# Buffer-reuse handshakes in the first attention loop and the final MLP loop moved to dedicated credit semaphores

A Trainium2 kernel in raw Bass, reviewed for correctness before it was run.

## The reference

~~~python
import numpy as np
import jax
import jax.numpy as jnp
def _softmax(x, axis=-1):
    return jax.nn.softmax(x, axis=axis)
def _gelu(x):
    return jax.nn.gelu(x, approximate=True)
def _silu(x):
    return jax.nn.silu(x)
def _sigmoid(x):
    return jax.nn.sigmoid(x)
def _layernorm(x, axis=-1, eps=1e-05):
    m = jnp.mean(x, axis=axis, keepdims=True)
    v = jnp.var(x, axis=axis, keepdims=True)
    return (x - m) / jnp.sqrt(v + eps)
def _scatter_add(tgt, idx, src, axis=0):
    return tgt.at[idx].add(src)
def _segment_sum(src, seg, n):
    return jax.ops.segment_sum(src, seg, n)
kernel_name = 'mk_vit_tower_d2_tok_img256_r4_c4d653'
def setup_inputs(seed: int=0):
    np.random.seed(seed)
    _w = jnp.asarray
    def _rec_inputs():
        import jax
        import jax.numpy as jnp
        _rk = jax.random.key(seed)
        x = -7.10856e-05 + 0.999911 * jax.random.normal(jax.random.fold_in(_rk, 1), (128, 1, 64, 64), jnp.float32)
        return x
    x = _rec_inputs()
    def _L0_tok_setup():
        import jax, jax.numpy as jnp
        import numpy as np
        INV_SQRT2 = 0.7071067811865476
        def haar_dwt2(x):
            lo = (x[..., ::2] + x[..., 1::2]) * INV_SQRT2
            hi = (x[..., ::2] - x[..., 1::2]) * INV_SQRT2
            cA = (lo[..., ::2, :] + lo[..., 1::2, :]) * INV_SQRT2
            cH = (lo[..., ::2, :] - lo[..., 1::2, :]) * INV_SQRT2
            cV = (hi[..., ::2, :] + hi[..., 1::2, :]) * INV_SQRT2
            cD = (hi[..., ::2, :] - hi[..., 1::2, :]) * INV_SQRT2
            return (cA, (cH, cV, cD))
        def wavedec2_maps(x, levels):
            a = x
            details = []
            for _ in range(levels):
                a, d = haar_dwt2(a)
                details.append(d)
            maps = [a]
            for d in reversed(details):
                maps.extend(d)
            return maps
        key = jax.random.key(seed)
        k1, k2 = jax.random.split(key)
        B, H, W_img = (64, 256, 256)
        x = jax.random.normal(k1, (B, 1, H, W_img), dtype=jnp.float32)
        n_maps = 1 + 3 * 2
        W = jax.random.normal(k2, (n_maps, 64), dtype=jnp.float32) * (1.0 / np.sqrt(n_maps))
        b = jnp.zeros((64,), dtype=jnp.float32)
        return {'x': x, 'W': W, 'b': b}
    _L0_tok_all = _L0_tok_setup()
    _L0_tok_in = {k: v for k, v in _L0_tok_all.items() if k in ('W', 'b')}
    del _L0_tok_all
    def _L0_attn_setup():
        import jax, jax.numpy as jnp
        import numpy as np
        import math
        N, HW, D = (8, 4096, 64)
        HEADS = 8
        key = jax.random.key(seed)
        ks = jax.random.split(key, 9)
        s = 1.0 / math.sqrt(D)
        return {'x': jax.random.normal(ks[0], (N, HW, D), jnp.float32), 'Wk': jax.random.normal(ks[1], (D, D), jnp.float32) * s, 'bk': jax.random.normal(ks[2], (D,), jnp.float32) * 0.01, 'Wq': jax.random.normal(ks[3], (D, D), jnp.float32) * s, 'bq': jax.random.normal(ks[4], (D,), jnp.float32) * 0.01, 'Wv': jax.random.normal(ks[5], (D, D), jnp.float32) * s, 'bv': jax.random.normal(ks[6], (D,), jnp.float32) * 0.01, 'Wr': jax.random.normal(ks[7], (D, D), jnp.float32) * s, 'br': jax.random.normal(ks[8], (D,), jnp.float32) * 0.01}
    _L0_attn_all = _L0_attn_setup()
    _L0_attn_in = {k: v for k, v in _L0_attn_all.items() if k in ('Wk', 'bk', 'Wq', 'bq', 'Wv', 'bv', 'Wr', 'br')}
    del _L0_attn_all
    def _L0_ffn_setup():
        import jax, jax.numpy as jnp
        import numpy as np
        D_MODEL = 64
        N_EXPERTS = 16
        HIDDEN = 128
        SCALE = 0.02
        key = jax.random.key(seed)
        ks = jax.random.split(key, 5)
        x = jax.random.normal(ks[0], (4, 2048, D_MODEL), dtype=jnp.float32)
        gate_w = jax.random.normal(ks[1], (D_MODEL, N_EXPERTS), dtype=jnp.float32) * SCALE
        gate_b = jnp.zeros((N_EXPERTS,), dtype=jnp.float32)
        w1 = jax.random.normal(ks[2], (N_EXPERTS, D_MODEL, HIDDEN), dtype=jnp.float32) * SCALE
        w2 = jax.random.normal(ks[3], (N_EXPERTS, D_MODEL, HIDDEN), dtype=jnp.float32) * SCALE
        w3 = jax.random.normal(ks[4], (N_EXPERTS, HIDDEN, D_MODEL), dtype=jnp.float32) * SCALE
        return {'x': x, 'gate_w': gate_w, 'gate_b': gate_b, 'w1': w1, 'w2': w2, 'w3': w3}
    _L0_ffn_all = _L0_ffn_setup()
    _L0_ffn_in = {k: v for k, v in _L0_ffn_all.items() if k in ('gate_w', 'gate_b', 'w1', 'w2', 'w3')}
    del _L0_ffn_all
    def _L1_attn_setup():
        import jax, jax.numpy as jnp
        import numpy as np
        D_MODEL = 64
        N_HEAD = 8
        def _l1_scores(q, k):
            scale = 1.0 / np.sqrt(q.shape[-1]).astype(np.float32)
            q_sbhw = q.transpose(1, 0, 2, 3)
            def one_query(qs):
                return -jnp.sum(jnp.abs(qs[:, None, :, :] - k), axis=-1) * scale
            s = jax.lax.map(one_query, q_sbhw)
            return s.transpose(1, 0, 2, 3)
        key = jax.random.key(seed)
        ks = jax.random.split(key, 3)
        b, t = (4, 250)
        x = jax.random.normal(ks[0], (b, t, D_MODEL), jnp.float32)
        wqv_w = 0.005 * jax.random.normal(ks[1], (3 * N_HEAD * D_MODEL, D_MODEL), jnp.float32)
        wqv_b = jnp.zeros((3 * N_HEAD * D_MODEL,), jnp.float32)
        wk = 0.005 * jnp.ones((N_HEAD, D_MODEL), jnp.float32)
        fanin_w = 0.005 * jax.random.normal(ks[2], (D_MODEL, D_MODEL), jnp.float32)
        fanin_b = jnp.zeros((D_MODEL,), jnp.float32)
        return dict(x=x, wqv_w=wqv_w, wqv_b=wqv_b, wk=wk, fanin_w=fanin_w, fanin_b=fanin_b)
    _L1_attn_all = _L1_attn_setup()
    _L1_attn_in = {k: v for k, v in _L1_attn_all.items() if k in ('wqv_w', 'wqv_b', 'wk', 'fanin_w', 'fanin_b')}
    del _L1_attn_all
    def _L1_ffn_setup():
        import jax, jax.numpy as jnp
        import numpy as np
        B, T, IN_DIM = (64, 64, 64)
        HID, OUT_DIM = (128, 64)
        N_LAYERS, N_EXPERTS, N_SHARED = (2, 16, 1)
        key = jax.random.key(seed)
        ks = jax.random.split(key, 10)
        s = 0.02
        x = jax.random.normal(ks[0], (B, T, IN_DIM), dtype=jnp.float32)
        route_id = jax.random.randint(ks[1], (B,), 0, N_EXPERTS)
        Wi = jax.random.normal(ks[2], (HID, IN_DIM), dtype=jnp.float32) * s
        bi = jnp.zeros((HID,), dtype=jnp.float32)
        Wr = jax.random.normal(ks[3], (N_LAYERS, N_EXPERTS, HID, HID), dtype=jnp.float32) * s
        br = jax.random.normal(ks[4], (N_LAYERS, N_EXPERTS, HID), dtype=jnp.float32) * s
        Ws = jax.random.normal(ks[5], (N_LAYERS, N_SHARED, HID, HID), dtype=jnp.float32) * s
        bs = jax.random.normal(ks[6], (N_LAYERS, N_SHARED, HID), dtype=jnp.float32) * s
        Wo = jax.random.normal(ks[7], (OUT_DIM, HID), dtype=jnp.float32) * s
        bo = jnp.zeros((OUT_DIM,), dtype=jnp.float32)
        return {'x': x, 'route_id': route_id, 'Wi': Wi, 'bi': bi, 'Wr': Wr, 'br': br, 'Ws': Ws, 'bs': bs, 'Wo': Wo, 'bo': bo}
    _L1_ffn_all = _L1_ffn_setup()
    _L1_ffn_in = {k: v for k, v in _L1_ffn_all.items() if k in ('route_id', 'Wi', 'bi', 'Wr', 'br', 'Ws', 'bs', 'Wo', 'bo')}
    del _L1_ffn_all
    return {'x': x, 'L0_tok_W': _L0_tok_in['W'], 'L0_tok_b': _L0_tok_in['b'], 'L0_attn_Wk': _L0_attn_in['Wk'], 'L0_attn_bk': _L0_attn_in['bk'], 'L0_attn_Wq': _L0_attn_in['Wq'], 'L0_attn_bq': _L0_attn_in['bq'], 'L0_attn_Wv': _L0_attn_in['Wv'], 'L0_attn_bv': _L0_attn_in['bv'], 'L0_attn_Wr': _L0_attn_in['Wr'], 'L0_attn_br': _L0_attn_in['br'], 'L0_ffn_gate_w': _L0_ffn_in['gate_w'], 'L0_ffn_gate_b': _L0_ffn_in['gate_b'], 'L0_ffn_w1': _L0_ffn_in['w1'], 'L0_ffn_w2': _L0_ffn_in['w2'], 'L0_ffn_w3': _L0_ffn_in['w3'], 'L1_attn_wqv_w': _L1_attn_in['wqv_w'], 'L1_attn_wqv_b': _L1_attn_in['wqv_b'], 'L1_attn_wk': _L1_attn_in['wk'], 'L1_attn_fanin_w': _L1_attn_in['fanin_w'], 'L1_attn_fanin_b': _L1_attn_in['fanin_b'], 'L1_ffn_route_id': _L1_ffn_in['route_id'], 'L1_ffn_Wi': _L1_ffn_in['Wi'], 'L1_ffn_bi': _L1_ffn_in['bi'], 'L1_ffn_Wr': _L1_ffn_in['Wr'], 'L1_ffn_br': _L1_ffn_in['br'], 'L1_ffn_Ws': _L1_ffn_in['Ws'], 'L1_ffn_bs': _L1_ffn_in['bs'], 'L1_ffn_Wo': _L1_ffn_in['Wo'], 'L1_ffn_bo': _L1_ffn_in['bo']}
def reference(x, L0_tok_W, L0_tok_b, L0_attn_Wk, L0_attn_bk, L0_attn_Wq, L0_attn_bq, L0_attn_Wv, L0_attn_bv, L0_attn_Wr, L0_attn_br, L0_ffn_gate_w, L0_ffn_gate_b, L0_ffn_w1, L0_ffn_w2, L0_ffn_w3, L1_attn_wqv_w, L1_attn_wqv_b, L1_attn_wk, L1_attn_fanin_w, L1_attn_fanin_b, L1_ffn_route_id, L1_ffn_Wi, L1_ffn_bi, L1_ffn_Wr, L1_ffn_br, L1_ffn_Ws, L1_ffn_bs, L1_ffn_Wo, L1_ffn_bo):
    import jax
    import jax.numpy as jnp
    def _L0_tok_ref(x, W, b):
        import jax, jax.numpy as jnp
        import numpy as np
        INV_SQRT2 = 0.7071067811865476
        def haar_dwt2(x):
            lo = (x[..., ::2] + x[..., 1::2]) * INV_SQRT2
            hi = (x[..., ::2] - x[..., 1::2]) * INV_SQRT2
            cA = (lo[..., ::2, :] + lo[..., 1::2, :]) * INV_SQRT2
            cH = (lo[..., ::2, :] - lo[..., 1::2, :]) * INV_SQRT2
            cV = (hi[..., ::2, :] + hi[..., 1::2, :]) * INV_SQRT2
            cD = (hi[..., ::2, :] - hi[..., 1::2, :]) * INV_SQRT2
            return (cA, (cH, cV, cD))
        def wavedec2_maps(x, levels):
            a = x
            details = []
            for _ in range(levels):
                a, d = haar_dwt2(a)
                details.append(d)
            maps = [a]
            for d in reversed(details):
                maps.extend(d)
            return maps
        imgs = x[:, 0]
        B = imgs.shape[0]
        maps = wavedec2_maps(imgs, 2)
        proc = [jax.image.resize(m, (B, 8, 8), method='bilinear') for m in maps]
        feat = jnp.stack(proc, axis=1)
        feat = feat.reshape(B, feat.shape[1], 64).transpose(0, 2, 1)
        return feat @ W + b
    def _L0_attn_ref(x, Wk, bk, Wq, bq, Wv, bv, Wr, br):
        import jax, jax.numpy as jnp
        import numpy as np
        import math
        N, HW, D = (8, 4096, 64)
        HEADS = 8
        n, hw, d = x.shape
        heads = HEADS
        hk = d // heads
        hv = d // heads
        flat = x.reshape(n, d, hw)
        keys = jnp.einsum('kd,ndl->nkl', Wk, flat) + bk[None, :, None]
        queries = jnp.einsum('kd,ndl->nkl', Wq, flat) + bq[None, :, None]
        values = jnp.einsum('vd,ndl->nvl', Wv, flat) + bv[None, :, None]
        K = jax.nn.softmax(keys.reshape(n, heads, hk, hw), axis=3)
        Q = jax.nn.softmax(queries.reshape(n, heads, hk, hw), axis=2)
        V = values.reshape(n, heads, hv, hw)
        context = jnp.einsum('nhkl,nhvl->nhkv', K, V)
        att = jnp.einsum('nhkv,nhkl->nhvl', context, Q)
        agg = att.reshape(n, heads * hv, hw)
        out = jnp.einsum('dv,nvl->ndl', Wr, agg) + br[None, :, None]
        return out.reshape(n, hw, d)
    def _L0_ffn_ref(x, gate_w, gate_b, w1, w2, w3):
        import jax, jax.numpy as jnp
        import numpy as np
        D_MODEL = 64
        N_EXPERTS = 16
        HIDDEN = 128
        SCALE = 0.02
        n_experts = w1.shape[0]
        logits = jnp.einsum('bsd,de->bse', x, gate_w) + gate_b
        probs = jax.nn.softmax(logits, axis=-1)
        top_probs, top_idx = jax.lax.top_k(probs, 2)
        top_probs = top_probs / jnp.sum(top_probs, axis=-1, keepdims=True)
        dispatch = jnp.sum(jax.nn.one_hot(top_idx, n_experts, dtype=x.dtype) * top_probs[..., None], axis=-2)
        h1 = jnp.einsum('bsd,edh->bseh', x, w1)
        h2 = jnp.einsum('bsd,edh->bseh', x, w2)
        hidden = jax.nn.silu(h1) * h2
        expert_out = jnp.einsum('bseh,eho->bseo', hidden, w3)
        return jnp.einsum('bseo,bse->bso', expert_out, dispatch)
    def _L1_attn_ref(x, wqv_w, wqv_b, wk, fanin_w, fanin_b):
        import jax, jax.numpy as jnp
        import numpy as np
        D_MODEL = 64
        N_HEAD = 8
        def _l1_scores(q, k):
            scale = 1.0 / np.sqrt(q.shape[-1]).astype(np.float32)
            q_sbhw = q.transpose(1, 0, 2, 3)
            def one_query(qs):
                return -jnp.sum(jnp.abs(qs[:, None, :, :] - k), axis=-1) * scale
            s = jax.lax.map(one_query, q_sbhw)
            return s.transpose(1, 0, 2, 3)
        b, t, d = x.shape
        h = N_HEAD
        v = (x @ wqv_w.T + wqv_b).reshape(b, t, 3 * h, d)
        q, vf, vb = (v[:, :, :h], v[:, :, h:2 * h], v[:, :, 2 * h:])
        k = x[:, :, None, :] * wk[None, None]
        a = _l1_scores(q, k)
        a = jnp.concatenate([a, jnp.zeros((b, 1, t, h), a.dtype)], axis=1)
        a = jax.nn.softmax(a, axis=1)[:, :t]
        bf = jnp.einsum('bsdh,bshw->bdhw', a, vf)
        bb = jnp.einsum('bdsh,bshw->bdhw', a, vb)
        o = (bf + bb).sum(axis=2).reshape(b, t, d)
        y = o * jax.nn.sigmoid(1.702 * o)
        y = y @ fanin_w.T + fanin_b
        return x + y
    def _L1_ffn_ref(x, route_id, Wi, bi, Wr, br, Ws, bs, Wo, bo):
        import jax, jax.numpy as jnp
        import numpy as np
        B, T, IN_DIM = (64, 64, 64)
        HID, OUT_DIM = (128, 64)
        N_LAYERS, N_EXPERTS, N_SHARED = (2, 16, 1)
        flat = x.reshape(-1, x.shape[-1])
        n_tok = flat.shape[0]
        route = jnp.repeat(route_id, n_tok // route_id.shape[0])
        h = jax.nn.relu(flat @ Wi.T + bi)
        n_layers, n_experts = (Wr.shape[0], Wr.shape[1])
        for l in range(n_layers):
            shared = (jnp.einsum('nd,shd->snh', h, Ws[l]) + bs[l][:, None, :]).mean(axis=0)
            routed = jnp.zeros_like(h)
            for e in range(n_experts):
                ye = h @ Wr[l, e].T + br[l, e]
                routed = routed + jnp.where((route == e)[:, None], ye, 0.0)
            h = jax.nn.relu(shared + routed + h)
        out = h @ Wo.T + bo
        return out.reshape(*x.shape[:-1], out.shape[-1])
    h = _L0_tok_ref(x, L0_tok_W, L0_tok_b)
    h = h + _L0_attn_ref(_layernorm(h, axis=-1), L0_attn_Wk, L0_attn_bk, L0_attn_Wq, L0_attn_bq, L0_attn_Wv, L0_attn_bv, L0_attn_Wr, L0_attn_br)
    h = h + _L0_ffn_ref(_layernorm(h, axis=-1), L0_ffn_gate_w, L0_ffn_gate_b, L0_ffn_w1, L0_ffn_w2, L0_ffn_w3)
    h = h + _L1_attn_ref(_layernorm(h, axis=-1), L1_attn_wqv_w, L1_attn_wqv_b, L1_attn_wk, L1_attn_fanin_w, L1_attn_fanin_b)
    h = h + _L1_ffn_ref(_layernorm(h, axis=-1), L1_ffn_route_id, L1_ffn_Wi, L1_ffn_bi, L1_ffn_Wr, L1_ffn_br, L1_ffn_Ws, L1_ffn_bs, L1_ffn_Wo, L1_ffn_bo)
    return h
_drawn_inputs = setup_inputs
def setup_inputs(seed=0):
    import zlib
    import numpy as np
    out = dict(_drawn_inputs(seed))
    spreads = {'L0_tok_b': (0.0, 0.1),
     'L0_ffn_gate_b': (0.0, 0.8),
     'L1_attn_wqv_b': (0.0, 2.0),
     'L1_attn_wk': (0.004999999888241291, 0.6),
     'L1_attn_fanin_b': (0.0, 0.1),
     'L1_ffn_bi': (0.0, 0.762),
     'L1_ffn_bo': (0.0, 0.1)}
    factors = {'L0_attn_bk': 200.0,
     'L0_attn_bq': 8.0,
     'L0_attn_bv': 5.956,
     'L0_attn_br': 7.891,
     'L0_ffn_gate_w': 8.0,
     'L0_ffn_w1': 8.0,
     'L0_ffn_w2': 8.0,
     'L0_ffn_w3': 8.0,
     'L1_attn_wqv_w': 200.0,
     'L1_attn_fanin_w': 64.0,
     'L1_ffn_Wi': 3.549,
     'L1_ffn_Wr': 8.0,
     'L1_ffn_br': 8.0,
     'L1_ffn_Ws': 8.0,
     'L1_ffn_bs': 8.0}
    for name, (base, spread) in spreads.items():
        noise = np.random.default_rng([zlib.crc32(name.encode()), seed]).standard_normal(out[name].shape)
        drawn = base * np.exp(spread * noise) if base else spread * noise
        out[name] = jnp.asarray(drawn.astype(out[name].dtype))
    for name, factor in factors.items():
        out[name] = (out[name] * factor).astype(out[name].dtype)
    return out
~~~

## The kernel before

This version passed the check below.

Parts that the change does not touch are left out, as marked.

~~~python
from contextlib import ExitStack
import numpy as np
import concourse.bass as bass
from concourse import mybir
F32 = mybir.dt.float32
F16 = mybir.dt.float16
I32 = mybir.dt.int32
ALU = mybir.AluOpType
ACT = mybir.ActivationFunctionType
AX = mybir.AxisListType
P = 128
IMGS = 128
S = 64
D = 64
PAIRS = IMGS // 2
HEADS = 8
EXPERTS = 16
HID = 128
EPS = 1e-5
G4 = PAIRS // 4
G8 = PAIRS // 8
W_SCALE = 64.0
LO_SCALE = 2048.0
KA = 96
QK = HEADS * D
# ... lines 26 to 36 left out
def wavelet_operators():
    l1, h1 = haar_rows(64)
    l2, h2 = haar_rows(32)
    return np.stack([resize_rows(16) @ l2 @ l1, resize_rows(16) @ h2 @ l1, resize_rows(32) @ l1, resize_rows(32) @ h1])
MAPS = [(0, 0), (1, 0), (0, 1), (1, 1), (3, 2), (2, 3), (3, 3)]
def constants():
# ... lines 43 to 67 left out
def build(nc, a, out, scratch):
    with ExitStack() as ctx:
        def sb(name, shape, dt=F32):
            return ctx.enter_context(nc.sbuf_tensor(name, shape, dt))
        def sem(name):
            return ctx.enter_context(nc.semaphore(name))
# ... lines 74 to 149 left out
        hm = big[:, 0:3072].rearrange("p (l a n) -> p l a n", l=3, a=2)
        hb = big[:, 3072:3584].rearrange("p (a n) -> p a n", a=2)
        fin = big[:, 3584:4096].rearrange("p (a n) -> p a n", a=2)
        pp = ctx.enter_context(nc.psum_tensor("pp", [P, 8, 512], F32))
        ps = [pp[:, i, :] for i in range(8)]
        x_in = [sem(f"x_in{k}") for k in range(4)]
        tok_in = sem("tok_in")
        attn_in = sem("attn_in")
        zeroed = sem("zeroed")
        mapw_ps = sem("mapw_ps")
        mapw_sb = sem("mapw_sb")
        rowed_ps = sem("rowed_ps")
        rowed_sb = sem("rowed_sb")
        tok_ps = sem("tok_ps")
        tok_sb = sem("tok_sb")
        tok_out = sem("tok_out")
        h_in = sem("h_in")
        ln_step = [sem(f"ln_step{k}") for k in range(4)]
        ln_sd = [sem(f"ln_sd{k}") for k in range(4)]
        xn_ready = [sem(f"xn_ready{k}") for k in range(4)]
        h_ready = [sem(f"h_ready{k}") for k in range(4)]
        x_all = big2[:, 0:PAIRS * D].rearrange("p (n j) -> p n j", j=64)
        tok_rows = big[:].rearrange("p (u n) -> p u n", u=8)
        B = {n: sem("b_" + n) for n in (
            "xs", "xs_free", "k_ps", "k_sb", "kmax", "kcen", "kexp", "ksum", "krec", "qv_ps", "qv_sb", "qmax", "qcen",
            "qexp", "qsum", "qrec", "qnorm", "kT_ps", "kT_sb", "qT_ps", "qT_sb", "ctx_ps", "ctx_sb", "att_ps", "att_sb",
            "out_ps", "out_sb")}
        moe_in = sem("moe_in")
        w12_in = sem("w12_in")
        w12_ready = sem("w12_ready")
        pads = sem("pads")
        C = {n: sem("c_" + n) for n in (
            "xs", "xT_ps", "xT_sb", "xh", "xl", "logit_ps", "logit_sb", "gate", "gap", "tanh", "disp",
            "h1_ps", "h2_ps", "silu", "hid", "y_ps", "yw", "acc", "sum")}
        l1_in = sem("l1_in")
        X = {n: sem("d_" + n) for n in (
            "xs", "xT_ps", "xT_sb", "xTq", "q_ps", "qh", "qd", "ql", "kf", "kh", "kd", "kl", "tb0", "tb1",
            "diff", "red", "exp", "attn", "z", "z1", "zr", "attk", "attq_ps", "attq", "o_ps", "sig", "den", "rden", "y",
            "yT_ps", "yT", "fan_ps", "hx", "sum", "vb_ps", "vb", "vf_ps", "vf")}
        mlp_in = sem("mlp_in")
        wc_ready = sem("wc_ready")
        M = {n: sem("e_" + n) for n in (
            "xs", "xT_ps", "xT", "h0_ps", "h0", "sel0", "sel1", "h1_ps", "h1", "h2_ps", "h2", "o_ps", "hb", "fin", "out")}
        block = ctx.enter_context(nc.Block())
        def layernorm_dve(dve, k):
            step = ln_step[k]
            total, mean, var, sd, r, t = (stat[:, n, :] for n in range(6))
            x = xn[:, 0:PAIRS, :]
            sq = big[:].rearrange("p (n d) -> p n d", d=D)
            dve.tensor_reduce(total, h[:], AX.X, ALU.add).then_inc(step, 1)
            dve.wait_ge(step, 1)
            dve.tensor_scalar(mean, total, 1.0 / D, None, ALU.mult).then_inc(step, 1)
            dve.wait_ge(step, 2)
            dve.tensor_tensor(x, h[:], mean.unsqueeze(2).to_broadcast([P, PAIRS, D]), ALU.subtract).then_inc(step, 1)
            dve.wait_ge(step, 3)
            dve.tensor_tensor(sq, x, x, ALU.mult).then_inc(step, 1)
            dve.wait_ge(step, 4)
            dve.tensor_reduce(total, sq, AX.X, ALU.add).then_inc(step, 1)
            dve.wait_ge(step, 5)
            dve.tensor_scalar(var, total, 1.0 / D, EPS, ALU.mult, ALU.add).then_inc(step, 1)
            dve.wait_ge(ln_sd[k], 1)
            dve.reciprocal(r, sd).then_inc(step, 1)
            dve.wait_ge(step, 7)
            dve.tensor_tensor(t, r, r, ALU.mult).then_inc(step, 1)
            dve.wait_ge(step, 8)
            dve.tensor_tensor(t, t, var, ALU.mult).then_inc(step, 1)
            dve.wait_ge(step, 9)
            dve.tensor_scalar(t, t, -0.5, 1.5, ALU.mult, ALU.add).then_inc(step, 1)
            dve.wait_ge(step, 10)
            dve.tensor_tensor(r, r, t, ALU.mult).then_inc(step, 1)
            dve.wait_ge(step, 11)
            dve.tensor_tensor(x, x, r.unsqueeze(2).to_broadcast([P, PAIRS, D]), ALU.mult).then_inc(xn_ready[k], 1)
        def layernorm_act(act, k):
            act.wait_ge(ln_step[k], 6)
            nc.scalar.activation(stat[:, 3, :], stat[:, 2, :], ACT.Sqrt).then_inc(ln_sd[k], 1)
        ATTN_IN = 16 * 18
        MOE_IN = 16 * 5
        L1_IN = 16 * 6
        MLP_IN = 16 * 6
        PADS = 14
        def ACC(_, g, k):
# ... lines 231 to 233 left out
        def _(sp):
# ... lines 235 to 273 left out
            sp.wait_ge(w12_ready, 2)
            sp.dma_start(wc, a["wrb_t"]).then_inc(mlp_in, 16)
            sp.dma_start(ws[:], a["wsb_t"]).then_inc(mlp_in, 16)
            sp.dma_start(wo[:], a["wo_t"]).then_inc(mlp_in, 16)
            sp.dma_start(bo[:], a["L1_ffn_bo"].partition_broadcast(P)).then_inc(mlp_in, 16)
            def fill_blocks(made, b):
                for kind in range(2):
                    for part in range(2):
                        ready = (("qh", 1), ("ql", 1), ("kh", 1), ("kl", 1))[2 * kind + part]
                        if b == 0:
                            sp.wait_ge(X[ready[0]], made)
                        for half in range(2):
                            src = qk[64 * b + 32 * half:64 * b + 32 * half + 32, kind, part, :]
                            to = slice(64 * kind + 32 * part, 64 * kind + 32 * part + 32)
                            dst = blocks[to, b, :, half, :] if kind == 0 else blocks[to, b, half, :, :]
                            sp.dma_start(dst, src.unsqueeze(1).to_broadcast([32, 2, QK])).then_inc(X[f"tb{b}"], 16)
            def spread(p, b):
                sp.wait_ge(X["exp"], 2 * p + b + 1)
                for j in range(2):
                    for x in range(4):
                        sp.dma_start(attn[64 * b + 32 * j:64 * b + 32 * j + 32, 16 * x:16 * x + 16, :].rearrange("p s h -> p (s h)"),
                                     expd[32 * x:32 * x + 32, b, P * j:P * j + P]).then_inc(X["attn"], 16)
            def pair(made, first):
                p = made - 2
                if not first:
                    sp.wait_ge(X["diff"], 32 * p)
                    fill_blocks(None, 1)
                sp.wait_ge(X["diff"], 32 * p + 16)
                fill_blocks(made, 0)
                spread(p, 0)
                spread(p, 1)
            fill_blocks(1, 0)
            fill_blocks(1, 1)
            pair(2, True)
            with sp.Fori(3, PAIRS + 2) as made:
                pair(made, False)
            sp.wait_ge(X["attn"], 16 * 16 * PAIRS)
            sp.wait_ge(X["tb0"], 16 * 8 * (PAIRS + 1))
            with sp.Fori(0, G4 // 2) as i:
                for b in range(2):
                    sp.wait_ge(M["fin"], 2 * i + b + 1)
                    sp.dma_start(out.rearrange("(p b) s d -> (b s) p d", b=2)[:, bass.ds(8 * i + 4 * b, 4), :],
                                 fin[:, b, :].rearrange("p (n d) -> p n d", d=D)).then_inc(M["out"], 16)
            sp.wait_ge(M["out"], 16 * G4)
        @block.tensor
        def _(pe):
            pe.wait_ge(tok_in, 16 * 4)
            for o in range(2):
                for c in range(8):
                    mm = pe.matmul(ps[6 + o][:, 64 * c:64 * c + 64], c_cols[:, o, c, :], tok_w[:], start=True, stop=True)
                mm.then_inc(mapw_ps, 1)
            def rows_of(u):
                pe.wait_ge(x_in[u], 16)
                for q in range(16):
                    for high in range(2):
                        mm = pe.matmul(ps[u][64 * high:64 * high + 64, 32 * q:32 * q + 32], x_all[:, 16 * u + q, :],
                                       c_rows[:, 32 * high:32 * high + 32], start=True, stop=True)
                mm.then_inc(rowed_ps, 1)
            def columns_of(u):
                if u == 0:
                    pe.wait_ge(mapw_sb, 2)
                pe.wait_ge(rowed_sb, u // 2 + 1)
                if u >= 2:
                    pe.wait_ge(tok_sb, u - 1)
                for o in range(2):
                    mm = pe.matmul(ps[4 + u % 2], rowed[:, o, 8 * u:8 * u + 8, :].rearrange("p q r -> p (q r)"),
                                   mapw[:, o, :], start=(o == 0), stop=(o == 1))
                mm.then_inc(tok_ps, 1)
            rows_of(0)
            for u in range(4):
                if u < 3:
                    rows_of(u + 1)
                columns_of(2 * u)
                columns_of(2 * u + 1)
            pe.wait_ge(attn_in, ATTN_IN)
            with pe.Fori(0, G8) as g:
                pe.wait_ge(B["xs"], g + 1)
                pe.matmul(ps[0], wk_bd[:], xs8[:], start=True, stop=True).then_inc(B["k_ps"], 1)
                for u in range(4):
                    mm = pe.matmul(ps[1 + u // 2][:, 256 * (u % 2):256 * (u % 2) + 256], xs8[:, P * u:P * u + P],
                                   wqv_bd[:].rearrange("p a b -> p (a b)"), start=True, stop=True)
                    if u % 2:
                        mm.then_inc(B["qv_ps"], 1)
                pe.wait_ge(B["kexp"], g + 1)
                for u in range(4):
                    mm = pe.transpose(ps[3][:, P * u:P * u + P], kexp[:, 2 * u:2 * u + 2, :].rearrange("p a b -> p (a b)"),
                                      ident[:])
                mm.then_inc(B["kT_ps"], 1)
                pe.wait_ge(B["qnorm"], g + 1)
                for u in range(4):
                    mm = pe.transpose(ps[4][:, P * u:P * u + P], qv[:, u, 0, :], ident[:])
                mm.then_inc(B["qT_ps"], 1)
                pe.wait_ge(B["kT_sb"], 2 * g + 2)
                for j in range(8):
                    mm = pe.matmul(ps[5 + j // 4][:, P * (j % 4):P * (j % 4) + P], kT[:, j % 2, j // 2, :], qv[:, j // 2, 1, :],
                                   start=True, stop=True)
                    if j % 4 == 3:
                        mm.then_inc(B["ctx_ps"], 1)
                pe.wait_ge(B["qT_sb"], g + 1)
                pe.wait_ge(B["ctx_sb"], g + 1)
                for j in range(8):
                    mm = pe.matmul(ps[7][:, 64 * j:64 * j + 64], ctx_bd[:, j, :], qT[:, 64 * j:64 * j + 64],
                                   start=True, stop=True)
                mm.then_inc(B["att_ps"], 1)
                pe.wait_ge(B["att_sb"], g + 1)
                pe.matmul(ps[0], wr_bd[:], att_sb[:], start=True, stop=True).then_inc(B["out_ps"], 1)
                pe.wait_ge(B["out_sb"], g + 1)
            pe.wait_ge(moe_in, MOE_IN)
            pe.wait_ge(w12_ready, 2)
            pe.wait_ge(pads, PADS)
            def moe_turn(g):
                pe.wait_ge(C["xs"], g + 1)
                for j in range(4):
                    m = D if j else P
                    mm = pe.transpose(ps[6][0:m, P * j:P * j + P], xs4[:, D * j:D * j + m], ident[:])
                mm.then_inc(C["xT_ps"], 1)
            def moe_gate(g):
                pe.wait_ge(C["xT_sb"], g + 1)
                for j in range(4):
                    mm = pe.matmul(ps[7][:, 16 * j:16 * j + 16], xT4[:, P * j:P * j + P], gate[:], start=True, stop=True)
                mm.then_inc(C["logit_ps"], 1)
            def moe_down(g, e, first):
                k = e // 2
                pe.wait_ge(C["hid"], 16 * g + e + 1)
                if e % 2 == 0 and not (first and k < 2):
                    pe.wait_ge(C["yw"], 8 * g + k - 1)
                for j in range(4):
                    mm = pe.matmul(ps[4 + k % 2][:, 256 * (e % 2) + D * j:256 * (e % 2) + D * j + D],
                                   hid[:, e % 2, P * j:P * j + P], w3[:, e, :], start=True, stop=True)
                mm.then_inc(C["y_ps"], 1)
            def moe_group(g, b, first):
                pe.wait_ge(C["xh"], g + 1)
                pe.wait_ge(C["xl"], g + 1)
                for e in range(EXPERTS):
                    if not (first and e < 2):
                        pe.wait_ge(C["silu"], 16 * g + e - 1)
                    for n, done in enumerate(("h1_ps", "h2_ps")):
                        if n and not (first and e < 2):
                            pe.wait_ge(C["hid"], 16 * g + e - 1)
                        pe.matmul(ps[2 * n + e % 2], w12_hi[:, n, e, :], x2[:, b, :], start=True, stop=False)
                        pe.matmul(ps[2 * n + e % 2], w12_lo[:, n, e, :], x2[:, b, :], start=False, stop=True).then_inc(C[done], 1)
                    if e > 0:
                        moe_down(g, e - 1, first)
                    if e == 1:
                        moe_turn(g + 1)
                    if e == 3:
# ... lines 420 to 430 left out
            def turn(p):
                pe.wait_ge(X["xs"], p + 1)
                pe.transpose(ps[4][:, 0:P], xs1[:], ident[:]).then_inc(X["xT_ps"], 1)
            def queries(p):
                pe.wait_ge(X["xTq"], 2 * p + 2)
# ... lines 436 to 454 left out
            def attend(p, b, image):
# ... lines 456 to 463 left out
                if image == 1:
                    mm.then_inc(X["o_ps"], 1)
            def turn_y(p):
                pe.wait_ge(X["y"], p + 1)
# ... lines 468 to 479 left out
                        mm = pe.matmul(ps[2 * (k % 2) + n], pick[:, 2 * t + n, :], blocks[:, image, blk // 2, blk % 2, :],
                                       start=True, stop=True)
                    mm.then_inc(X["diff"], 1)
                    if k == 1:
                        turn(p + 1)
                    if k == 3:
                        queries(p + 1)
                    if not first:
                        if k == 7:
                            turn_attn(p - 1)
                        if k in (11, 13):
                            attend(p - 1, 1 - b, (k - 11) // 2)
                        if k == 18:
                            turn_y(p - 1)
                        if k == 21:
                            fan_in(p - 1)
                    if k == 23:
                        values_b(p + 1, 1 - b)
                    if k in (24, 25, 26, 27):
                        values_f(p + 1, 1 - b, (k - 24) // 2, k % 2, first)
            turn(0)
            queries(0)
            values_b(0, 0)
            for n in range(4):
                values_f(0, 0, n // 2, n % 2, True)
            pair(0, 0, True)
            pair(1, 1, False)
            with pe.Fori(1, PAIRS // 2) as i:
                for b in range(2):
                    pair(2 * i + b, b, False)
            turn_attn(PAIRS - 1)
            attend(PAIRS - 1, 1, 0)
            attend(PAIRS - 1, 1, 1)
            turn_y(PAIRS - 1)
            fan_in(PAIRS - 1)
            pe.wait_ge(mlp_in, MLP_IN)
            pe.wait_ge(X["sum"], PAIRS)
            pe.wait_ge(pads, PADS + 2)
            with pe.Fori(0, G4 // 2) as i:
                for b in range(2):
                    pe.wait_ge(M["xs"], 2 * i + b + 1)
                    for j in range(4):
                        m = D if j else P
                        mm = pe.transpose(ps[4 * b][0:m, P * j:P * j + P], xs5[:, b, D * j:D * j + m], ident[:])
                    mm.then_inc(M["xT_ps"], 1)
                for b in range(2):
                    pe.wait_ge(M["xT"], 2 * i + b + 1)
                    pe.matmul(ps[4 * b + 1], wi[:], xT5[:, b, :], start=True, stop=True).then_inc(M["h0_ps"], 1)
                for l in range(2):
                    for b in range(2):
                        pe.wait_ge(M[f"h{l}"], (1, 4)[l] * (2 * i + b + 1))
                        pe.wait_ge(M[f"sel{l}"], 2 * i + b + 1)
                        for j in range(4):
                            mm = pe.matmul(ps[4 * b + 2 + l][:, P * j:P * j + P], wsel[:, l, b, j, 0:HID],
                                           hm[:, l, b, P * j:P * j + P], start=True, stop=True)
                        mm.then_inc(M[f"h{l + 1}_ps"], 1)
                for b in range(2):
                    pe.wait_ge(M["h2"], 4 * (2 * i + b + 1))
                    for j in range(4):
                        mm = pe.matmul(ps[4 * b][:, D * j:D * j + D], hm[:, 2, b, P * j:P * j + P], wo[:], start=True, stop=True)
                    mm.then_inc(M["o_ps"], 1)
                pe.wait_ge(M["fin"], 2 * i + 2)
        @block.scalar
        def _(act):
            act.dma_start(c_cols[:].rearrange("p a b c -> p (a b c)"), a["c_cols"]).then_inc(tok_in, 16)
            act.dma_start(tok_w[:], a["L0_tok_W"]).then_inc(tok_in, 16)
            act.dma_start(c_rows[:], a["c_rows"]).then_inc(tok_in, 16)
            act.dma_start(tok_b[:], a["L0_tok_b"].partition_broadcast(P)).then_inc(tok_in, 16)
            for o in range(2):
                act.wait_ge(mapw_ps, o + 1)
                nc.scalar.copy(mapw[:, o, :], ps[6 + o]).then_inc(mapw_sb, 1)
            for u in range(4):
                act.wait_ge(rowed_ps, u + 1)
                nc.scalar.copy(rowed[:, :, 16 * u:16 * u + 16, :].rearrange("p o q r -> p q o r"),
                               ps[u].rearrange("p (q o r) -> p q o r", q=16, o=2)).then_inc(rowed_sb, 1)
            layernorm_act(act, 0)
            act.wait_ge(attn_in, ATTN_IN)
            with act.Fori(0, G8) as g:
                act.wait_ge(B["k_ps"], g + 1)
                nc.scalar.activation(kexp[:].rearrange("p a b -> p (a b)"), ps[0], ACT.Identity,
                                     bias=bk2[:, 0:1]).then_inc(B["k_sb"], 1)
                act.wait_ge(B["kcen"], g + 1)
                nc.scalar.activation(kexp[:], kexp[:], ACT.Exp).then_inc(B["kexp"], 1)
                act.wait_ge(B["qcen"], g + 1)
                nc.scalar.activation(qv[:, :, 0, :], qv[:, :, 0, :], ACT.Exp).then_inc(B["qexp"], 1)
                act.wait_ge(B["kT_ps"], g + 1)
                for b in range(2):
                    half = slice(64 * b, 64 * b + 64)
                    nc.scalar.copy(kT[half, b, :, :].rearrange("p a b -> p (a b)"), ps[3][half, :]).then_inc(B["kT_sb"], 1)
                act.wait_ge(B["qT_ps"], g + 1)
                nc.scalar.copy(qT[:], ps[4]).then_inc(B["qT_sb"], 1)
                act.wait_ge(B["att_ps"], g + 1)
                nc.scalar.copy(att_sb[:], ps[7]).then_inc(B["att_sb"], 1)
            layernorm_act(act, 1)
            act.wait_ge(w12_in, 16 * 4)
            nc.scalar.activation(w12_hi[:].rearrange("p w e n -> p (w e n)"), big2[:, 0:PAIRS * D], ACT.Copy, scale=W_SCALE).then_inc(w12_ready, 1)
            def moe_x(g, b):
                act.wait_ge(C["xT_ps"], g + 1)
                act.wait_ge(C["logit_ps"], g)
                nc.scalar.copy(xT4[0:D, :], ps[6][0:D, :]).then_inc(C["xT_sb"], 1)
                nc.scalar.copy(x2[0:D, b, :], ps[6][0:D, :]).then_inc(C["xh"], 1)
            def moe_group(g, b, first):
                for e in range(EXPERTS):
                    act.wait_ge(C["h1_ps"], 16 * g + e + 1)
                    if not (first and e < 2):
                        act.wait_ge(C["hid"], 16 * g + e - 1)
# ... lines 586 to 600 left out
            def prepare_x(p, b):
                act.wait_ge(X["xT_ps"], p + 1)
                nc.scalar.copy(xT1[0:D, b, :], ps[4][0:D, 0:P]).then_inc(X["xT_sb"], 1)
                act.wait_ge(X["q_ps"], p)
# ... lines 605 to 632 left out
            def gate_o(p):
                act.wait_ge(X["o_ps"], p + 1)
                nc.scalar.activation(osb[:, 0, :], ps[7][:, 0:D], ACT.Exp, scale=-1.702).then_inc(X["sig"], 1)
            def turned_y(p):
                act.wait_ge(X["yT_ps"], p + 1)
                nc.scalar.copy(yT[0:D, :], ps[7][0:D, 128:128 + P]).then_inc(X["yT"], 1)
            def values(p, b, first):
                act.wait_ge(X["vb_ps"], p + 1)
                if not first:
                    act.wait_ge(X["o_ps"], p - 1)
                nc.scalar.copy(vb[:, b].rearrange("p h d -> p (h d)"), ps[5]).then_inc(X["vb"], 1)
                act.wait_ge(X["vf_ps"], p + 1)
# ... lines 645 to 675 left out
            with act.Fori(0, G4 // 2) as i:
                for b in range(2):
                    act.wait_ge(M["xT_ps"], 2 * i + b + 1)
                    nc.scalar.copy(xT5[0:D, b, :], ps[4 * b][0:D, :]).then_inc(M["xT"], 1)
                for b in range(2):
                    act.wait_ge(M["h0_ps"], 2 * i + b + 1)
                    nc.scalar.activation(hm[:, 0, b, :], ps[4 * b + 1], ACT.Relu).then_inc(M["h0"], 1)
                for l in range(2):
                    for b in range(2):
# ... lines 685 to 689 left out
        def _(dve):
# ... lines 691 to 711 left out
            with dve.Fori(0, G8) as g:
# ... lines 713 to 750 left out
                dve.scalar_tensor_tensor(out=hg, in0=ps[0].rearrange("p (n d) -> p n d", d=D), scalar=br2[:, 0:1],
                                         in1=hg, op0=ALU.add, op1=ALU.add).then_inc(B["out_sb"], 1)
            dve.wait_ge(B["out_sb"], G8)
            layernorm_dve(dve, 1)
            dve.wait_ge(w12_ready, 1)
# ... lines 756 to 759 left out
            GATE = 14
# ... lines 761 to 818 left out
            def moe_group(g, b, first):
                gates = None
                for e in range(EXPERTS):
                    dve.wait_ge(C["h2_ps"], 16 * g + e + 1)
                    dve.wait_ge(C["silu"], 16 * g + e + 1)
                    if not (first and e < 2):
# ... lines 825 to 884 left out
                            key_sums(p - 1)
                        if k == 16:
                            gate_o(p - 1)
                        if k == 24:
                            finish(p - 1, slot)
            low_q(0)
            pair(0, 0, None, True)
            pair(1, 1, slice(0, 1), False)
            with dve.Fori(1, PAIRS // 2) as i:
                for b in range(2):
                    pair(2 * i + b, b, bass.ds(2 * i + b - 1, 1), False)
            key_sums(PAIRS - 1)
            gate_o(PAIRS - 1)
            finish(PAIRS - 1, slice(PAIRS - 1, PAIRS))
            dve.wait_ge(X["sum"], PAIRS)
            layernorm_dve(dve, 3)
            dve.memset(xT5[D:KA], 0.0).then_inc(pads, 1)
            dve.wait_ge(pads, PADS + 1)
            dve.memset(xT5[D:D + 1], 1.0).then_inc(pads, 1)
            dve.wait_ge(mlp_in, MLP_IN)
            for l in range(2):
                dve.tensor_tensor(ws[:, l, 0:HID], ws[:, l, 0:HID], ident[:], ALU.add).then_inc(wc_ready, 1)
            dve.wait_ge(wc_ready, 2)
            for l in range(2):
                dve.tensor_tensor(wc[:, l], wc[:, l], ws[:, l, :].unsqueeze(1).to_broadcast([P, EXPERTS, HID + 1]),
                                  ALU.add).then_inc(wc_ready, 1)
            dve.wait_ge(wc_ready, 4)
            with dve.Fori(0, G4 // 2) as i:
                for b in range(2):
                    for j in range(4):
                        r = dve.value_load(route[0:1, bass.ds(8 * i + 4 * b + j, 1)], min_val=0, max_val=EXPERTS - 1)
                        for l in range(2):
                            op = dve.tensor_copy(wsel[:, l, b, j, :].unsqueeze(1), wc[:, l, bass.ds(r, 1), :])
                            if j == 3:
                                op.then_inc(M[f"sel{l}"], 1)
                for b in range(2):
                    dve.wait_ge(M["o_ps"], 2 * i + b + 1)
                    dve.wait_ge(M["hb"], 2 * i + b + 1)
                    dve.wait_ge(M["out"], 32 * i)
                    dve.tensor_tensor(fin[:, b, :], ps[4 * b][:, 0:4 * D], hb[:, b, :], ALU.add).then_inc(M["fin"], 1)
        @block.gpsimd
        def _(pool):
            pool.wait_ge(xn_ready[0], 1)
            with pool.Fori(0, G8) as g:
                pool.wait_ge(B["out_sb"], g)
                nc.gpsimd.tensor_copy(xs8[:].rearrange("p (n d) -> p n d", d=D), xn[:, bass.ts(g, 8), :]).then_inc(B["xs"], 1)
            def load_x(g, at):
                if at is not None:
                    pool.wait_ge(C["xT_ps"], g)
                nc.gpsimd.tensor_copy(xs4[:].rearrange("p (n d) -> p n d", d=D), xn[:, at or slice(0, 4), :]).then_inc(C["xs"], 1)
            def moe_group(g, here, following):
                load_x(g + 1, following)
                for k in range(8):
                    pool.wait_ge(C["yw"], 8 * g + k + 1)
                    for n in range(2):
                        if k == 0 and n == 0:
                            pool.wait_ge(C["sum"], g)
                            nc.gpsimd.tensor_tensor(acc[:], yw[:, 0, 0, :], yw[:, 0, 1, :], ALU.add).then_inc(C["acc"], 1)
                        elif k > 0:
                            pool.wait_ge(C["acc"], 15 * g + 2 * k - 1 + n)
                            nc.gpsimd.tensor_tensor(acc[:], acc[:], yw[:, k % 2, n, :], ALU.add).then_inc(C["acc"], 1)
                pool.wait_ge(C["acc"], 15 * g + 15)
                hg = h[:, here, :]
                nc.gpsimd.tensor_tensor(hg, hg, acc[:].rearrange("p (n d) -> p n d", d=D), ALU.add).then_inc(C["sum"], 1)
            pool.wait_ge(xn_ready[1], 1)
            load_x(0, None)
            for b in range(2):
                moe_group(b, slice(4 * b, 4 * b + 4), slice(4 * b + 4, 4 * b + 8))
            with pool.Fori(1, G4 // 2) as i:
                for b in range(2):
                    moe_group(2 * i + b, bass.ds(8 * i + 4 * b, 4), bass.ds(8 * i + 4 * b + 4, 4))
            def load_pair(p, at):
                pool.wait_ge(X["xT_ps"], p)
                pool.wait_ge(X["kf"], p)
                nc.gpsimd.tensor_copy(xs1[:, 0:D].unsqueeze(1), xn[:, at, :]).then_inc(X["xs"], 1)
            def keys(p):
                pool.wait_ge(X["xs"], p + 1)
                pool.wait_ge(X["kh"], p)
                pool.wait_ge(X["kd"], p)
                nc.gpsimd.tensor_tensor(kf[:], xs1[:, 0:D].unsqueeze(1).to_broadcast([P, HEADS, D]), wk_b[:], ALU.mult).then_inc(X["kf"], 1)
            def low_k(p):
                pool.wait_ge(X["kh"], p + 1)
                pool.wait_ge(X["kl"], p)
                nc.gpsimd.tensor_tensor(lo_f[:, 1, :], kf[:].rearrange("p h d -> p (h d)"), qk[:, 1, 0, :],
                                        ALU.subtract).then_inc(X["kd"], 1)
            def normalise(p):
                pool.wait_ge(X["zr"], p + 1)
                pool.wait_ge(X["o_ps"], p)
                nc.gpsimd.tensor_tensor(attk[:].rearrange("p h s -> p s h"), attn[:],
                                        zst[:, 2, :].unsqueeze(1).to_broadcast([P, S, HEADS]), ALU.mult).then_inc(X["attk"], 1)
            def residual(p, at):
                pool.wait_ge(X["sum"], p)
                nc.gpsimd.tensor_tensor(hx[:].unsqueeze(1), h[:, at, :], xn[:, at, :], ALU.add).then_inc(X["hx"], 1)
            def pair(p, last, following, first):
                load_pair(p + 1, following)
                keys(p + 1)
                low_k(p + 1)
                if not first:
                    normalise(p - 1)
                    residual(p - 1, last)
            pool.wait_ge(xn_ready[2], 1)
            pool.wait_ge(pads, PADS)
            pool.wait_ge(l1_in, L1_IN)
            load_pair(0, slice(0, 1))
            keys(0)
            low_k(0)
            pair(0, None, slice(1, 2), True)
            pair(1, slice(0, 1), slice(2, 3), False)
            with pool.Fori(1, PAIRS // 2) as i:
                for b in range(2):
                    pair(2 * i + b, bass.ds(2 * i + b - 1, 1), bass.ds(2 * i + b + 1, 1), False)
            normalise(PAIRS - 1)
            residual(PAIRS - 1, slice(PAIRS - 1, PAIRS))
            pool.wait_ge(xn_ready[3], 1)
            pool.wait_ge(mlp_in, MLP_IN)
            with pool.Fori(0, G4 // 2) as i:
                for b in range(2):
                    pool.wait_ge(M["xT_ps"], 2 * i)
                    nc.gpsimd.tensor_copy(xs5[:, b, :].rearrange("p (n d) -> p n d", d=D),
                                          xn[:, bass.ds(8 * i + 4 * b, 4), :]).then_inc(M["xs"], 1)
                for b in range(2):
                    pool.wait_ge(M["fin"], 2 * i)
                    nc.gpsimd.tensor_tensor(hb[:, b, :].rearrange("p (n d) -> p n d", d=D), h[:, bass.ds(8 * i + 4 * b, 4), :],
                                            bo[:].unsqueeze(1).to_broadcast([P, 4, D]), ALU.add).then_inc(M["hb"], 1)
def kernel(**inputs):
    import concourse.bacc as bacc
    from concourse.bass_utils import run_bass_kernel_spmd
    f = {n: np.ascontiguousarray(v) for n, v in inputs.items()}
    x = f.pop("x").reshape(PAIRS, 2, 64, 64).transpose(1, 2, 0, 3).reshape(P, PAIRS, 64)
    f["x_rows"] = np.ascontiguousarray(x)
    for new, old in (("wk0_t", "L0_attn_Wk"), ("wq0_t", "L0_attn_Wq"), ("wv0_t", "L0_attn_Wv"), ("wr0_t", "L0_attn_Wr")):
        f[new] = np.ascontiguousarray(f.pop(old).T)
    f["wqv_t"] = np.ascontiguousarray(f.pop("L1_attn_wqv_w").T)
    f["fanin_t"] = np.ascontiguousarray(f.pop("L1_attn_fanin_w").T)
    f["wi_t"] = np.ascontiguousarray(f.pop("L1_ffn_Wi").T)
    f["wo_t"] = np.ascontiguousarray(f.pop("L1_ffn_Wo").T)
    f["wrb_t"] = np.concatenate([f.pop("L1_ffn_Wr").transpose(3, 0, 1, 2), f.pop("L1_ffn_br").transpose(2, 0, 1)[..., None]], 3)
    f["wsb_t"] = np.concatenate([f.pop("L1_ffn_Ws")[:, 0].transpose(2, 0, 1), f.pop("L1_ffn_bs")[:, 0].T[..., None]], 2)
    f.update(constants())
    nc = bacc.Bacc("TRN2", target_bir_lowering=False, num_devices=1)
    a = {n: nc.dram_tensor("in_" + n, v.shape, mybir.dt.from_np(v.dtype), kind="ExternalInput").ap() for n, v in f.items()}
    out = nc.dram_tensor("out", (IMGS, S, D), F32, kind="ExternalOutput").ap()
    scratch = nc.dram_tensor("token_rows", (IMGS * S, D), F32, kind="Internal").ap()
    build(nc, a, out, scratch)
    r = run_bass_kernel_spmd(nc, [{"in_" + n: v for n, v in f.items()}], core_ids=[0])
    return r.results[0]["out"]
~~~

## The change

The change gives three reused buffer sets their own credit semaphore: `xs8` through `B["xs_free"]`, `xs5` and `hb` through `M["free"]`, and `fin` through `M["sent"]`. The engine that waits for the end of a trip posts one credit before its loop and one after each trip. The producer waits for credit `i + 1` where it used to wait on progress semaphores shared with other consumers. The arithmetic and the data layout stay as they were.

~~~diff
--- before.py
+++ after.py
@@ -188,9 +188,9 @@
             "yT_ps", "yT", "fan_ps", "hx", "sum", "vb_ps", "vb", "vf_ps", "vf")}
         mlp_in = sem("mlp_in")
         wc_ready = sem("wc_ready")
         M = {n: sem("e_" + n) for n in (
-            "xs", "xT_ps", "xT", "h0_ps", "h0", "sel0", "sel1", "h1_ps", "h1", "h2_ps", "h2", "o_ps", "hb", "fin", "out")}
+            "xs", "xT_ps", "xT", "h0_ps", "h0", "sel0", "sel1", "h1_ps", "h1", "h2_ps", "h2", "o_ps", "hb", "fin", "out", "free", "sent")}
         block = ctx.enter_context(nc.Block())
         def layernorm_dve(dve, k):
             step = ln_step[k]
             total, mean, var, sd, r, t = (stat[:, n, :] for n in range(6))
@@ -308,13 +308,16 @@
             with sp.Fori(3, PAIRS + 2) as made:
                 pair(made, False)
             sp.wait_ge(X["attn"], 16 * 16 * PAIRS)
             sp.wait_ge(X["tb0"], 16 * 8 * (PAIRS + 1))
+            sp.sem_inc(M["sent"], 1)
             with sp.Fori(0, G4 // 2) as i:
                 for b in range(2):
                     sp.wait_ge(M["fin"], 2 * i + b + 1)
                     sp.dma_start(out.rearrange("(p b) s d -> (b s) p d", b=2)[:, bass.ds(8 * i + 4 * b, 4), :],
                                  fin[:, b, :].rearrange("p (n d) -> p n d", d=D)).then_inc(M["out"], 16)
+                sp.wait_ge(M["out"], 32 * i + 32)
+                sp.sem_inc(M["sent"], 1)
             sp.wait_ge(M["out"], 16 * G4)
         @block.tensor
         def _(pe):
             pe.wait_ge(tok_in, 16 * 4)
@@ -345,8 +348,9 @@
                     rows_of(u + 1)
                 columns_of(2 * u)
                 columns_of(2 * u + 1)
             pe.wait_ge(attn_in, ATTN_IN)
+            pe.sem_inc(B["xs_free"], 1)
             with pe.Fori(0, G8) as g:
                 pe.wait_ge(B["xs"], g + 1)
                 pe.matmul(ps[0], wk_bd[:], xs8[:], start=True, stop=True).then_inc(B["k_ps"], 1)
                 for u in range(4):
@@ -377,8 +381,9 @@
                 mm.then_inc(B["att_ps"], 1)
                 pe.wait_ge(B["att_sb"], g + 1)
                 pe.matmul(ps[0], wr_bd[:], att_sb[:], start=True, stop=True).then_inc(B["out_ps"], 1)
                 pe.wait_ge(B["out_sb"], g + 1)
+                pe.sem_inc(B["xs_free"], 1)
             pe.wait_ge(moe_in, MOE_IN)
             pe.wait_ge(w12_ready, 2)
             pe.wait_ge(pads, PADS)
             def moe_turn(g):
@@ -514,8 +519,9 @@
             fan_in(PAIRS - 1)
             pe.wait_ge(mlp_in, MLP_IN)
             pe.wait_ge(X["sum"], PAIRS)
             pe.wait_ge(pads, PADS + 2)
+            pe.sem_inc(M["free"], 1)
             with pe.Fori(0, G4 // 2) as i:
                 for b in range(2):
                     pe.wait_ge(M["xs"], 2 * i + b + 1)
                     for j in range(4):
@@ -538,8 +544,9 @@
                     for j in range(4):
                         mm = pe.matmul(ps[4 * b][:, D * j:D * j + D], hm[:, 2, b, P * j:P * j + P], wo[:], start=True, stop=True)
                     mm.then_inc(M["o_ps"], 1)
                 pe.wait_ge(M["fin"], 2 * i + 2)
+                pe.sem_inc(M["free"], 1)
         @block.scalar
         def _(act):
             act.dma_start(c_cols[:].rearrange("p a b c -> p (a b c)"), a["c_cols"]).then_inc(tok_in, 16)
             act.dma_start(tok_w[:], a["L0_tok_W"]).then_inc(tok_in, 16)
@@ -919,15 +926,15 @@
                                 op.then_inc(M[f"sel{l}"], 1)
                 for b in range(2):
                     dve.wait_ge(M["o_ps"], 2 * i + b + 1)
                     dve.wait_ge(M["hb"], 2 * i + b + 1)
-                    dve.wait_ge(M["out"], 32 * i)
+                    dve.wait_ge(M["sent"], i + 1)
                     dve.tensor_tensor(fin[:, b, :], ps[4 * b][:, 0:4 * D], hb[:, b, :], ALU.add).then_inc(M["fin"], 1)
         @block.gpsimd
         def _(pool):
             pool.wait_ge(xn_ready[0], 1)
             with pool.Fori(0, G8) as g:
-                pool.wait_ge(B["out_sb"], g)
+                pool.wait_ge(B["xs_free"], g + 1)
                 nc.gpsimd.tensor_copy(xs8[:].rearrange("p (n d) -> p n d", d=D), xn[:, bass.ts(g, 8), :]).then_inc(B["xs"], 1)
             def load_x(g, at):
                 if at is not None:
                     pool.wait_ge(C["xT_ps"], g)
@@ -998,13 +1005,12 @@
             pool.wait_ge(xn_ready[3], 1)
             pool.wait_ge(mlp_in, MLP_IN)
             with pool.Fori(0, G4 // 2) as i:
                 for b in range(2):
-                    pool.wait_ge(M["xT_ps"], 2 * i)
+                    pool.wait_ge(M["free"], i + 1)
                     nc.gpsimd.tensor_copy(xs5[:, b, :].rearrange("p (n d) -> p n d", d=D),
                                           xn[:, bass.ds(8 * i + 4 * b, 4), :]).then_inc(M["xs"], 1)
                 for b in range(2):
-                    pool.wait_ge(M["fin"], 2 * i)
                     nc.gpsimd.tensor_tensor(hb[:, b, :].rearrange("p (n d) -> p n d", d=D), h[:, bass.ds(8 * i + 4 * b, 4), :],
                                             bo[:].unsqueeze(1).to_broadcast([P, 4, D]), ALU.add).then_inc(M["hb"], 1)
 def kernel(**inputs):
     import concourse.bacc as bacc
~~~

## The check

The check is the build for the chip, then a run in the instruction-level simulator with its race detector on. The run must end, and the outputs must be finite and agree with the reference within bounds. The ways it can end:

A. it passes
B. a data race: two accesses to the same memory (SBUF, PSUM or DRAM) that nothing orders, a PSUM bank conflict among them
C. a semaphore race: a wait that different increments can meet, or an increment or clear that is not ordered with a wait and can change what the wait sees
D. deadlock or hang: instructions wait on each other for ever, whether the build finds the cycle, the simulator stops, or the run times out
E. NaN or inf turns up in an output or on the way
F. wrong values: finite, but they differ from the reference by more than the check allows
G. a read of memory that was never written or still holds another tile's data, or an access out of bounds
H. the build refuses the kernel: no space, an operand or instruction that the hardware rules do not allow, or a check of the builder such as low-precision accumulation
I. the chip stops the program with an error

## The review, before the run

**`xs8` (pool writes, PE reads).** The pool now waits `pool.wait_ge(B["xs_free"], g + 1)`. PE posts one credit after `attn_in`, then one per trip after `pe.wait_ge(B["out_sb"], g + 1)`. At pool trip g the value g+1 means g finished trips.
- A `sem_inc` alone does not prove that earlier matmuls have completed, but the `out_sb` wait in front of it does. That increment comes from the DVE op that reads the `wr_bd` product in `ps[0]`, and PE issues that matmul after both groups that read `xs8`.
- The old wait was `out_sb >= g`, so the guarantee is the same and passes through PE.
- Trip 0 newly depends on PE reaching `attn_in`. Nothing shown before that point makes PE wait for the pool, so no cycle forms.
- The count ends at 9 for `G8 = 8`. Credit g+2 cannot appear before the pool has passed its wait for g+1, because PE's trip g needs `B["xs"] >= g + 1`.

**`xs5` (pool writes, PE transposes).** The old wait was `xT_ps >= 2*i`; the new one is `M["free"] >= i + 1`. PE posts that value after `pe.wait_ge(M["fin"], 2 * i + 2)` of trip i-1, so `fin >= 2*i`. `fin` follows `o_ps`, which follows the transposes of both halves. The new wait is stricter: it gives up prefetch but not safety.

**`hb` (pool writes, DVE reads).** Its `pool.wait_ge(M["fin"], 2 * i)` is gone, so this place deserves the least trust. In each trip both `free` waits come before both `hb` writes on the same pool stream. Credit i+1 already implies `fin >= 2*i`. `fin` is incremented by the very `tensor_tensor` that reads `hb[:, b, :]`, so both halves have been read.
- On trip 0 `hb` lies in `big`, which `layernorm_dve(dve, 3)` uses as `sq`. `pool.wait_ge(xn_ready[3], 1)` still stands before the loop.

**`fin` (DVE writes, output DMA reads).** SP posts one `sent` before the loop. In each trip it issues two DMAs of 16, waits `M["out"] >= 32*i + 32` and posts another. DVE trip i needs `sent >= i + 1`, which means `out >= 32*i`, the old condition.
- Two DMAs share `out`, but the SP wait asks for the full total issued so far, so a partial completion cannot satisfy it.
- With `G4 = 16` there are eight trips. The last in-loop wait is 32·7+32 = 256, which equals the final `16 * G4`.
- Both DVE waits of trip i use i+1. Credit i+2 needs `fin >= 2*i + 2`, which comes after both waits.

**Deadlock, walked for trip i of the MLP.** The pool gets `free` i+1 and writes both `xs5` halves and both `hb` halves. PE and ACT run through to `o_ps`. DVE has `sent` i+1 and emits two `fin`. PE then posts `free`, and SP sends and posts `sent`. Every wait points to the same trip or the previous one.
- The first `free` waits for `mlp_in`, `X["sum"]` and `pads`; none of these needs MLP work from the pool.
- The first `sent` follows SP's wait for its own `attn` and `tb0` DMAs, which belong to the previous phase.

**Semaphore ownership.** `xs_free` was already declared and has no visible use in the old version. PE is its only visible incrementer. `free` has only PE and `sent` only SP. Each has one waiting engine, and since a single engine posts all its credits, no rival increment can meet a wait. A use of `xs_free` in the left-out lines would upset this, but nothing shown suggests one.

**Build.** Two semaphores are added to about 137 named ones, well under the 256 that the Trainium skill's overview gives for a core, although some are reserved. `sem_inc` is new in the visible code, so its form is a small risk.

**Numerics, shapes and PSUM banks.** No compute operand changes. Reuse of banks such as `ps[4 * b]` across MLP trips is still held by PE's `fin` wait.

Chances: A 87%, B 2%, C 4%, D 3%, E 0%, F 1%, G 0%, H 3%, I 0%.

Forecast: A

## The result

The version passed the check.

## Which parts matter

Each of these was run through the same check:

- the change without its part at lines 312 to 317 (from `with sp.Fori(0, G4 // 2) as i:`) of the kernel before: deadlocked ("DeadlockException: Deadlock detected! / simulate(): machine quiescent with 7 timeline(s) still parked — deadlock: /   core 0 I-2222: parked on SemWait { wait: SyncWait { sync_type: semaphore, id: 235, ant_name: Some("e_fin"), wait_mode: sem_ge_reg, wait_value: None, wait_reg: Some("PE_tmp_2172") }, receive_overhead_ns: 12 }")
- the change without its part at lines 923 to 929 (from `dve.wait_ge(M["out"], 32 * i)`) of the kernel before: passed the check
- the change without its part at lines 1002 to 1006 (from `pool.wait_ge(M["xT_ps"], 2 * i)`) of the kernel before: passed the check

## Why

**Semaphore values.** `sent` and `free` each get one credit before the loop and one per trip. With `G4 // 2 = 8` trips both end at 9, and the largest wait is 8. `xs_free` counts the same way over `G8 = 8` trips. Among the printed lines, each has one incrementing engine and one waiting engine.

**`fin`, DVE against the output DMA.** DVE overwrites `fin` after `dve.wait_ge(M["sent"], i + 1)`. For i > 0, SP posts that credit after `sp.wait_ge(M["out"], 32 * i + 32)` of the trip before, so `out` has reached 32·i. The Trainium skill's page "DMA: Bandwidth & Descriptors" warns that two transfers in flight on one semaphore can fill each other's count. Here SP waits for the total of everything issued, so a partial sum cannot pass. The last in-loop wait is 256, which equals `16 * G4`.

One run decides how DVE and SP depend on each other. Without the part at lines 312 to 317 the version deadlocked, and the tool shows an engine parked on `e_fin` with a `PE_tmp` register.
- In DVE's code the wait on `sent` stands before the `tensor_tensor` that increments `fin`.
- In PE's code `pe.wait_ge(M["fin"], 2 * i + 2)` stands before `pe.sem_inc(M["free"], 1)`.
- SP holds the posting of `sent`, and that posting was taken out. DVE therefore stops before `fin`, and PE waits for a `fin` that never comes.

The range 312 to 317 spans both postings, the one before the loop and the one at its end, so by the code DVE stops in trip 0. The message itself does not name the trip.

The part at lines 923 to 929 holds two waits: this one and, at line 929, the pool's wait for `xs8`. With both old forms restored (`out >= 32*i` and `out_sb >= g`), the version passed. The full version passed with the new forms, so this check accepts either and did not need the new ones.

**`xs5`, pool against PE.** Credit i+1 follows PE's wait for `fin >= 2*i`. The chain back is visible: `xT_ps` is waited for by ACT, ACT posts `M["xT"]`, PE waits for that before its later matmuls, `o_ps` follows, and DVE waits for `o_ps` before `fin`. Both halves have then been read.

**`hb`, pool against DVE.** The deleted `pool.wait_ge(M["fin"], 2 * i)` is implied by `free >= i + 1`, which the pool passes earlier in the same trip. The instruction that increments `fin` is the one that reads `hb`. With both old pool waits restored, the version passed too.

**`xs8`, pool against PE.** PE posts after `pe.wait_ge(B["out_sb"], g + 1)`, at the end of a trip whose reads of `xs8` come first. The old wait was on `out_sb >= g`, so for g > 0 the condition is the same by way of PE, and trip 0 now waits for PE to pass `attn_in`. The run without lines 923 to 929 put this old wait back together with DVE's, and passed; taking out PE's postings of `xs_free` was not run.

**Slips that would break it (not run).** Waiting for `sent >= i` would let DVE overwrite `fin` while the previous trip's DMAs may still read it. Posting `free` before PE's wait on `fin` would remove the order with the `hb` reads. Leaving out a credit before a loop would stop trip 0.

**Not settled.** No run that passed removes a wait without putting the old one back, so the race freedom of each new wait rests on the full version's pass and on reading the code. Nothing shown measures whether the change gains or loses time.

## On a chip

The Trainium skill's page "PSUM — Partial Sum Buffer" says that sequencer-only instructions such as semaphore operations wait only for earlier work to be dispatched, not completed, so PE's `sem_inc` credits inside the loops rest on the `wait_ge` in front of each one. By that reading of the code the order should hold on a chip. No chip run or timing is shown, so hardware behaviour and speed stay open.

## The review in hindsight

The forecast was right. The deciding step was to translate each credit back into the old condition: `free` i+1 "already implies `fin >= 2*i`", and `sent` i+1 "means `out >= 32*i`, the old condition". The two passing runs, one with DVE's old wait and the pool's old `xs8` wait restored and one with the pool's old `xs5` and `hb` waits restored, do not contradict that translation.

The walk of trip i, with "DVE has `sent` i+1 and emits two `fin`. PE then posts `free`", also names the links that stop when SP's posting is removed, as the deadlocked run shows. The place given the least trust, the deleted wait for `hb`, was closed by the order of waits within the pool's own stream. No real flaw stands out in the review.

## What to carry to other kernels

When a wait on a progress semaphore becomes a wait on a credit semaphore, translate credit i+1 back into the old condition and confirm that it is at least as strong. Count the credit before the loop and one per trip against the largest wait: the run that lost SP's postings deadlocked. An engine other than the one that lacks its credit may appear in the message, so follow the chain through code order. A sequencer-issued credit that releases a buffer already in use by compute instructions needs in front of it a wait on real completion or, where those instructions are that engine's own, an explicit drain. For a DMA total that must cover every transfer in flight on its semaphore, check that the wait asks for everything issued on that semaphore so far.
